# A change to a kernel

A Trainium2 kernel in Tile for eight cores. Each change is traced through the code before it is run; then its result is given, and at the end why.

## The inputs

From the reference program:

~~~python
kernel_name = 'mk_metaformer_d1_conv_nchw128_r4_de9199'
_drawn_inputs = setup_float32
def setup_float32(seed: int=0):
    np.random.seed(seed)
    _w = jnp.asarray
    def _rec_inputs():
        import jax
        import jax.numpy as jnp
        _gk = jax.random.key(0)
        x = -7.109e-05 + 0.9999 * jax.random.normal(jax.random.fold_in(_gk, 1), (8, 32, 64, 64), jnp.float32)
        return x
    x = _rec_inputs()
    def _L0_conv_setup():
        import jax, jax.numpy as jnp
        import numpy as np
        HEADS = 4
        DIM_HEAD = 32
        LN_EPS = 1e-05
        key = jax.random.key(0)
        k1, k2, k3 = jax.random.split(key, 3)
        B, C, T, F = (8, 32, 64, 64)
        hidden = HEADS * DIM_HEAD
        x = jax.random.normal(k1, (B, C, T, F), dtype=jnp.float32)
        w_qkv = jax.random.normal(k2, (hidden * 3, C), dtype=jnp.float32) * (1.0 / np.sqrt(C))
        b_qkv = jnp.zeros((hidden * 3,), dtype=jnp.float32)
        w_out = jax.random.normal(k3, (C, hidden), dtype=jnp.float32) * (1.0 / np.sqrt(hidden))
        b_out = jnp.zeros((C,), dtype=jnp.float32)
        g_ln = jnp.ones((C,), dtype=jnp.float32)
        return {'x': x, 'w_qkv': w_qkv, 'b_qkv': b_qkv, 'w_out': w_out, 'b_out': b_out, 'g_ln': g_ln}
    _L0_conv_all = _L0_conv_setup()
    _L0_conv_in = {k: v for k, v in _L0_conv_all.items() if k in ('w_qkv', 'b_qkv', 'w_out', 'b_out', 'g_ln')}
    del _L0_conv_all
    def _L0_ffn_setup():
        import jax, jax.numpy as jnp
        import numpy as np
        B, N, D, C, E, K = (8, 2048, 32, 32, 8, 2)
        key = jax.random.key(0)
        k0, k1, k2 = jax.random.split(key, 3)
        x = jax.random.normal(k0, (B, N, D), dtype=jnp.float32)
        router_w = jax.random.normal(k1, (D, E), dtype=jnp.float32) * 0.05
        router_b = jnp.zeros((E,), dtype=jnp.float32)
        expert_w = jax.random.normal(k2, (E, D, C), dtype=jnp.float32) * (1.0 / np.sqrt(D))
        expert_b = jnp.zeros((E, C), dtype=jnp.float32)
        return {'x': x, 'router_w': router_w, 'router_b': router_b, 'expert_w': expert_w, 'expert_b': expert_b}
    _L0_ffn_all = _L0_ffn_setup()
    _L0_ffn_in = {k: v for k, v in _L0_ffn_all.items() if k in ('router_w', 'router_b', 'expert_w', 'expert_b')}
    del _L0_ffn_all
    return {'x': x, 'L0_conv_w_qkv': _L0_conv_in['w_qkv'], 'L0_conv_b_qkv': _L0_conv_in['b_qkv'], 'L0_conv_w_out': _L0_conv_in['w_out'], 'L0_conv_b_out': _L0_conv_in['b_out'], 'L0_conv_g_ln': _L0_conv_in['g_ln'], 'L0_ffn_router_w': _L0_ffn_in['router_w'], 'L0_ffn_router_b': _L0_ffn_in['router_b'], 'L0_ffn_expert_w': _L0_ffn_in['expert_w'], 'L0_ffn_expert_b': _L0_ffn_in['expert_b']}
def setup_float32(seed=0):
    import zlib
    import numpy as np
    out = dict(_drawn_inputs(seed))
    spreads = {'L0_conv_b_qkv': (0.0, 2.0),
     'L0_conv_b_out': (0.0, 0.1),
     'L0_conv_g_ln': (1.0, 0.2),
     'L0_ffn_router_b': (0.0, 0.1),
     'L0_ffn_expert_b': (0.0, 0.1)}
    factors = {'L0_conv_w_qkv': 8.0, 'L0_conv_w_out': 8.0}
    for name, (base, spread) in spreads.items():
        noise = np.random.default_rng([zlib.crc32(name.encode()), seed]).standard_normal(out[name].shape)
        drawn = base * np.exp(spread * noise) if base else spread * noise
        out[name] = jnp.asarray(drawn.astype(out[name].dtype))
    for name, factor in factors.items():
        out[name] = (out[name] * factor).astype(out[name].dtype)
    return out
def setup_inputs():
    return {k: jnp.asarray(v).astype(jnp.bfloat16) for k, v in setup_float32(0).items()}
~~~

## The kernel

This version passes the check below. Lines that stand in the diff are not repeated here, as marked.

~~~python
import numpy as np
import ml_dtypes
import concourse.bass as bass
from concourse import mybir
from concourse.libnrt import logical_to_physical_core_id, PhysicalAddress
from concourse.replica_groups import get_dma_mask_from_physical
F32 = mybir.dt.float32
F32R = mybir.dt.float32r
BF = mybir.dt.bfloat16
I32 = mybir.dt.int32
ACT = mybir.ActivationFunctionType
ALU = mybir.AluOpType
AX = mybir.AxisListType
ENG = mybir.EngineType
LN_EXP_SET = 6
NORM2_LIMIT = 160.0
def input_shard_spec():
    return {"x": (("core_a", "core_b", "hbm"), None, None, None)}
def kernel(tc, ins, outs):
    nc = tc.nc
    x_d = ins["x"]
    wqkv, bqkv = ins["L0_conv_w_qkv"], ins["L0_conv_b_qkv"]
    wout, bout, gln = ins["L0_conv_w_out"], ins["L0_conv_b_out"], ins["L0_conv_g_ln"]
    rw, rb = ins["L0_ffn_router_w"], ins["L0_ffn_router_b"]
    ew, eb = ins["L0_ffn_expert_w"], ins["L0_ffn_expert_b"]
    out = outs[0]
    p = np.arange(128)
    eye = np.eye(128)
    bdg = (p[:, None] // 32 == p[None, :] // 32).astype(np.float64)
    cen = eye - bdg / 32.0
    gm = (p[:, None] // 32 == np.arange(4)[None, :]).astype(np.float64)
    z = np.zeros((128, 44))
    for i in range(44):
        if i % 16 >= 12:
            z[:, i] = gm[:, i % 16 - 12]
    last = (p % 32 == 31).astype(np.float64)[:, None]
    sel = np.zeros((128, 4, 128))
    for t in range(4):
        for g in range(4):
# ... lines 40 to 52 stand in the diff
        nc.vector.memset(wz[:], 0.0)
        xv = x_d[:, :, :, :].rearrange("b c (g t) f -> (b g) c (t f)", g=4)
        x = P.tile([128, 1024], BF, name="x")
        cb = P.tile([128, NCB], BF, name="cb")
        nc.sync.dma_start(out=x[:, 0:512], in_=xv[:, :, 0:512])
        nc.scalar.dma_start(out=cb[:], in_=cb_d[:, :])
        wb3 = P.tile([128, 3, 33], BF, name="wb3")
        nc.sync.dma_start(out=x[:, 512:1024], in_=xv[:, :, 512:1024])
        nc.scalar.dma_start(out=wb3[:, :, 0:32], in_=wqkv[:, :].rearrange("(s p) c -> p s c", s=3))
        nc.sync.dma_start(out=wb3[:, :, 32:33], in_=bqkv[:].rearrange("(s p) -> p s", s=3).unsqueeze(2))
        won = P.tile([32, 128], BF, name="won")
        nc.sync.dma_start(out=won[:], in_=wout[:, :])
        sel = P.tile([128, 4, 128], BF, name="sel")
        nc.sync.dma_start(out=sel[:].rearrange("p a b -> p (a b)"), in_=se_d[:, :])
# ... lines 67 to 72 stand in the diff
        rwr = P.tile([128, 8], BF, name="rwr")
        nc.sync.dma_start(out=rwr[:], in_=rw[:, :].unsqueeze(0).to_broadcast([4, 32, 8]))
        rbt = P.tile([128, 8], BF, name="rbt")
        nc.sync.dma_start(out=rbt[:], in_=rb[:].unsqueeze(0).to_broadcast([128, 8]))
        ebr = P.tile([32, 32], BF, name="ebr")
        nc.sync.dma_start(out=ebr[:], in_=eb[:, :].unsqueeze(0).to_broadcast([4, 8, 32]))
        ewr = P.tile([128, 8, 32], BF, name="ewr")
        for g in range(4):
            nc.gpsimd.dma_start(out=ewr[32 * g:32 * g + 32, :, :], in_=ew[:, :, :].rearrange("e d c -> d e c"))
        eps1 = P.tile([128, 1], F32, name="eps1")
        nc.vector.memset(eps1[:], 1e-6)
        eps2 = P.tile([128, 1], F32, name="eps2")
        nc.vector.memset(eps2[:], 1e-5)
        onec = P.tile([128, 1], BF, name="onec")
        nc.vector.memset(onec[:], 1.0)
        xt = P.tile([128, 32, 32], BF, name="xt")
# ... lines 89 to 107 stand in the diff
        nc.tensor.matmul(vas[0], bdgb, sq[:, parts[0]], start=True, stop=True)
        nc.tensor.matmul(xcs[2][:], cenb, x[:, parts[2]], start=True, stop=True)
        nc.tensor.matmul(vas[1], bdgb, sq[:, parts[1]], start=True, stop=True)
        nc.vector.tensor_copy(wr[:], wb3[:, 0:2, 0:32].unsqueeze(2).to_broadcast([128, 2, 4, 32]))
        tp = PC.tile([128, 2, 128], BF, name="pt")
        for i in range(2):
            nc.tensor.transpose(tp[:, i, :], wr[:, i].rearrange("p g c -> p (g c)"), ident)
# ... lines 115 to 121 stand in the diff
            nc.scalar.activation(ln[:], vas[i], ACT.Ln, bias=eps1[:, 0:1])
            rs = W.tile([128, w], F32, name="rs%d" % w)
            nc.scalar.activation(rs[:], ln[:], ACT.Exp, scale=-0.5)
            if i == 0:
                nc.vector.tensor_copy(wT[:], tp[:])
            if i == 1:
                bqf = P.tile([128, 1], F32, name="bqf")
                nc.vector.tensor_copy(bqf[:], wb3[:, 0, 32:33])
            nc.vector.tensor_tensor(xl[:, s], xcs[i][:, 0:w], rs[:], ALU.mult)
        wqT, wkT = wT[:, 0, :], wT[:, 1, :]
        bocg = P.tile([128, 1], F32, name="bocg")
        boc = bocg[:, 0:1]
        glf = P.tile([128, 1], F32, name="glf")
        wvr = P.tile([128, 4, 32], BF, name="wvr")
        gx = P.tile([128, 4, 33], BF, name="gx")
        nc.gpsimd.tensor_copy(gx[:, :, 32:33], lastb.unsqueeze(1).to_broadcast([128, 4, 1]))
        nc.gpsimd.tensor_tensor(wvr[:, :, 0:31], wb3[:, 2, 0:31].unsqueeze(1).to_broadcast([128, 4, 31]),
# ... lines 139 to 162 stand in the diff
        wos = P.tile([128, 1], F32, name="wos")
        woc = P.tile([128, 32], F32, name="woc")
        wom = P.tile([128, 4, 32], BF, name="wom")
        rk = P.tile([128, 1], F32, name="rk")
        mo = P.tile([128, 32], BF, name="mo")
        def grp(g):
            return slice(32 * g, 32 * g + 32)
        def true_max():
            ones = P.tile([128, 128], BF, name="ones")
            nc.vector.memset(ones[:], 1.0)
            mk8 = P.tile([128, 8], F32, name="mk8")
            for g in range(4):
                for h in range(2):
                    kc = PB.tile([128, 512], F32, name="b")
                    nc.tensor.matmul(kc[:], wkT[grp(g), :], xl[grp(g), halves[h]], start=True, stop=True)
                    nc.vector.reduce_max(mk8[:, 2 * g + h:2 * g + h + 1], kc[:], AX.X)
            mk = P.tile([128, 1], BF, name="mk")
            nc.vector.reduce_max(mk[:], mk8[:], AX.X)
            mkp = PB.tile([1, 128], F32, name="b")
            nc.tensor.matmul(mkp[:], mk[:], ident, start=True, stop=True)
            nmk = P.tile([128, 128], BF, name="nmk")
            nc.vector.memset(nmk[:], 0.0)
            nc.vector.tensor_scalar(nmk[0:1, :], mkp[:], -1.0, None, ALU.mult)
            bqp = PB.tile([1, 128], BF, name="b")
            nc.tensor.transpose(bqp[:], wb3[:, 0, 32:33], ident)
            bqr = P.tile([128, 128], BF, name="bqr")
            nc.vector.memset(bqr[:], 0.0)
            nc.vector.tensor_copy(bqr[0:1, :], bqp[:])
            mq = P.tile([128, 8, 4, 4], BF, name="mq")
            nmq = P.tile([128, 1024], BF, name="nmq")
            nc.vector.memset(nmq[:], 0.0)
            for hh in range(2):
                for g in range(4):
                    qp = PB.tile([128, 4, 128], F32, name="b")
                    nc.tensor.matmul(qp[:], ones[:], bqr[:].unsqueeze(1).to_broadcast([128, 4, 128]), start=True, stop=False)
                    for t in range(4):
                        b = 128 * (4 * hh + t)
                        nc.tensor.matmul(qp[:, t, :], xl[grp(g), b:b + 128], wqT[grp(g), :], start=False, stop=t == 3)
                    nc.vector.reduce_max(mq[:, 4 * hh:4 * hh + 4, g, :], qp[:].rearrange("p t (h d) -> p t h d", d=32), AX.X)
            for h in range(2):
                mqp = PB.tile([16, 512], BF, name="b")
                for t in range(4):
                    nc.tensor.transpose(mqp[:, 128 * t:128 * t + 128],
                                        mq[:, 4 * h + t].rearrange("p g h -> p (g h)"), ident)
                nc.vector.tensor_scalar(nmq[0:16, halves[h]], mqp[:], -1.0, None, ALU.mult)
            return ones, nmk, nmq
        def q_exp(h, g2, nmq):
            s = halves[h]
            qc = PA.tile([128, 2, 512], F32, name="a")
            if nmq is not None:
                for i in range(2):
                    nc.tensor.matmul(qc[:, i, :], sel[:, 2 * g2 + i, :], nmq[:, s], start=True, stop=False)
            for i in range(2):
                g = 2 * g2 + i
# ... lines 217 to 223 stand in the diff
                                     qe[:, g, 512 * h + 128 * t:512 * h + 128 * t + 128], start=t == 0, stop=t == 3)
            return sp
        def q_ln(sp):
            lq = W.tile([128, 128], F32, name="lq")
            nc.scalar.activation(lq[:], sp[:], ACT.Ln)
            return lq
        def q_recip(lq):
            rq = W.tile([128, 128], BF, name="rq")
            nc.scalar.activation(rq[:], lq[:], ACT.Exp, scale=-1.0)
            return rq
        def q_spread(g2, rq):
            rp = PA.tile([128, 2, 512], F32, name="a")
            for t in range(4):
                for i in range(2):
                    g = 2 * g2 + i
                    nc.tensor.matmul(rp[:, i, 128 * t:128 * t + 128], sel[grp(g), t, :], rq[grp(g), :], start=True, stop=True)
            return rp
        def q_spread1(g2, rq):
            rp = [PB.tile([128, 512], F32, name="b") for _ in range(2)]
            for t in range(4):
                for i in range(2):
                    g = 2 * g2 + i
                    nc.tensor.matmul(rp[i][:, 128 * t:128 * t + 128], sel[grp(g), t, :], rq[grp(g), :], start=True, stop=True)
            return rp
        def q_norm1(h, g, rp):
            nc.vector.tensor_tensor(qn[:, g, halves[h]], rp[:], qe[:, g, halves[h]], ALU.mult)
        def q_norm(h, g2, rp):
            g = slice(2 * g2, 2 * g2 + 2)
            nc.vector.tensor_tensor(qn[:, g, halves[h]], rp[:], qe[:, g, halves[h]], ALU.mult)
        def k_exp(hh, g2, shift):
            kp = PA.tile([128, 2, 4, 128], F32, name="a")
            if shift is not None:
                ones, nmk = shift
                for i in range(2):
                    nc.tensor.matmul(kp[:, i], ones[:], nmk[:].unsqueeze(1).to_broadcast([128, 4, 128]), start=True, stop=False)
            for t in range(4):
                b = 128 * (4 * hh + t)
                for i in range(2):
                    g = 2 * g2 + i
                    nc.tensor.matmul(kp[:, i, t, :], xl[grp(g), b:b + 128], wkT[grp(g), :],
                                     start=shift is None, stop=shift is None or t == 3)
            ke = W.tile([128, 2, 4, 128], BF, name="ke")
            nc.scalar.activation(ke[:], kp[:], ACT.Exp)
            return ke
        def k_sums(pt, hh, g2, ke):
            for t in range(4):
                for i in range(2):
                    j = (2 * t + i) % 4
                    first = hh == 0 and g2 == 0 and t < 2
                    end = hh == 1 and g2 == 1 and t >= 2
                    nc.tensor.matmul(pt[grp(j), :], xt[:, 16 * hh + 4 * t + 2 * g2 + i, :], ke[:, i, t, :], start=first, stop=end)
        wsq = P.tile([128, 2, 33], BF, name="wsq")
        wsf = P.tile([128, 2, 33], F32, name="wsf")
        wn2 = P.tile([128, 2], F32, name="wn2")
        bad = P.tile([128, 2], BF, name="bad")
        flag = P.tile([1, 1], I32, name="flag")
        def bound():
            nc.vector.tensor_tensor(wsq[:], wb3[:, 0:2, :], coef, ALU.mult)
            nc.vector.tensor_tensor(wsf[:], wsq[:], wb3[:, 0:2, :], ALU.mult)
            nc.vector.reduce_sum(wn2[:], wsf[:], AX.X)
            nc.vector.tensor_scalar(bad[:], wn2[:], NORM2_LIMIT, None, ALU.is_ge)
            bdp = PB.tile([1, 1], F32, name="b")
            nc.tensor.matmul(bdp[:], onec[:], bad[:, 0:1], start=True, stop=False)
            nc.tensor.matmul(bdp[:], onec[:], bad[:, 1:2], start=False, stop=True)
            nc.vector.tensor_scalar(flag[:], bdp[:], 0.0, None, ALU.is_gt)
        def attention(shifts, first):
            shift, nmq = shifts
            q_exp(0, 0, nmq)
            q_exp(0, 1, nmq)
            if first:
                xtp = PC.tile([128, 32, 32], BF, name="pt")
                for t in range(4):
                    nc.tensor.transpose(xtp[:, 4 * t:4 * t + 4, :].rearrange("p g c -> p (g c)"),
                                        xl[:, 128 * t:128 * t + 128], ident)
                nc.vector.tensor_copy(xt[:, 0:16, 0:31], xtp[:, 0:16, 0:31])
            ke00 = k_exp(0, 0, shift)
            if first:
                for t in range(4, 8):
                    nc.tensor.transpose(xtp[:, 4 * t:4 * t + 4, :].rearrange("p g c -> p (g c)"),
                                        xl[:, 128 * t:128 * t + 128], ident)
                nc.vector.tensor_copy(xt[:, 16:32, 0:31], xtp[:, 16:32, 0:31])
                wtp = PB.tile([128, 32], BF, name="b")
                nc.tensor.transpose(wtp[:], won[:], ident[0:32, 0:32])
            ke01 = k_exp(0, 1, shift)
            sp = q_sums(0)
            lq = q_ln(sp)
            rq = q_recip(lq)
            if first:
                nc.vector.reduce_sum(wos[:], wtp[:], AX.X)
                nc.vector.tensor_scalar(wos[:], wos[:], -1.0 / 32.0, None, ALU.mult)
                nc.vector.tensor_scalar(woc[:], wtp[:], wos[:, 0:1], 32.0 ** -0.5 / 4096.0, ALU.add, ALU.mult)
                nc.vector.tensor_tensor(wom[:], woc[:].unsqueeze(1).to_broadcast([128, 4, 32]),
                                        gmb.unsqueeze(2).to_broadcast([128, 4, 32]), ALU.mult)
            pt = PC.tile([128, 128], F32, name="pt")
# ... lines 318 to 345 stand in the diff
            q_exp(1, 1, nmq)
            nc.vector.reciprocal(rk[:], mp[:, 32:33])
            nc.vector.tensor_scalar(mo[:], mp[:, 0:32], rk[:, 0:1], None, ALU.mult)
        attention((None, None), True)
        need = nc.values_load(flag[0:1, 0:1], engines=(ENG.PE, ENG.Activation, ENG.DVE), min_val=0, max_val=1)
        with tc.If(need, preferred_fallthrough_block=False):
# ... lines 352 to 365 stand in the diff
                    nc.tensor.matmul(self.op[grp(g), :], mo[:], qn[:, g, self.s], start=True, stop=True)
            def square2(self):
                self.sq2 = W.tile([128, 512], BF, name="sq2")
                nc.scalar.activation(self.sq2[:], self.op[:], ACT.Square, bias=boc)
            def var2(self):
                self.va = PB.tile([128, 512], F32, name="b")
                nc.tensor.matmul(self.va[:], bdgb, self.sq2[:], start=True, stop=True)
            def ln2(self):
                self.ln = W.tile([128, 512], F32, name="ln512")
                nc.scalar.activation(self.ln[:], self.va[:], ACT.Ln, bias=eps2[:, 0:1])
            def exp2(self):
                self.rs = W.tile([128, 512], F32, name="rs512")
                nc.scalar.activation(self.rs[:], self.ln[:], ACT.Exp, scale=-0.5)
            def norm2(self):
                nc.vector.scalar_tensor_tensor(tmp[:, self.s], self.op[:], boc, self.rs[:], ALU.add, ALU.mult)
            def center(self):
                self.tc = PB.tile([128, 512], F32, name="b")
                nc.tensor.matmul(self.tc[:], cenb, x[:, self.s], start=True, stop=False)
                nc.tensor.matmul(self.tc[:], cgr[:], tmp[:, self.s], start=False, stop=True)
# ... lines 385 to 400 stand in the diff
                self.r3 = W.tile([128, 4, 4], F32, name="r3")
                nc.scalar.activation(self.r3[:], l3[:], ACT.Exp, scale=-0.5)
            def experts(self, u):
                y = [PA.tile([128, 2, 2, 256], F32, name="a") for _ in range(2)]
# ... lines 405 to 412 stand in the diff
                nc.scalar.copy(ys[:, k:k + 2].rearrange("p t (g c) -> p g t c", g=4)[:, 2 * g2:2 * g2 + 2], y[:])
            def scores(self):
                lr = W.tile(G, F32, name="lr")
                nc.vector.tensor_tensor(lr[:], self.lv[:, :, 0:32].rearrange("p t (g e) -> p t g e", e=8),
                                        self.r3[:].unsqueeze(3).to_broadcast(G), ALU.mult)
                self.lg = W.tile(G, F32, name="lg")
                nc.vector.tensor_tensor(self.lg[:], lr[:], rbt[:].unsqueeze(1).unsqueeze(2).to_broadcast(G), ALU.add)
            def tops(self):
                self.mx = W.tile([128, 4, 4, 8], F32, name="mx")
                for t in range(4):
                    for g in range(4):
                        nc.vector.max(self.mx[:, t, g, :], self.lg[:, t, g, :])
            def shifted(self):
                m1, m2 = self.mx[:, :, :, 0:1], self.mx[:, :, :, 1:2]
                self.dd = W.tile([128, 4, 4, 9], F32, name="dd")
                nc.vector.tensor_tensor(self.dd[:, :, :, 8:9], m2, m1, ALU.subtract)
                nc.vector.tensor_tensor(self.dd[:, :, :, 0:8], self.lg[:], m1.to_broadcast(G), ALU.subtract)
                self.k2 = W.tile(G, F32, name="k2")
                nc.vector.tensor_tensor(self.k2[:], self.lg[:], m2.to_broadcast(G), ALU.is_ge)
            def exps(self):
                self.ex = W.tile([128, 4, 4, 9], F32, name="ex")
                nc.scalar.activation(self.ex[:], self.dd[:], ACT.Exp)
            def gates(self):
# ... lines 436 to 456 stand in the diff
        class Chunk:
            def __init__(self, s):
                self.s, self.w = s, s.stop - s.start
            def residual(self):
# ... lines 461 to 468 stand in the diff
                    nc.tensor.matmul(self.fp[:, 128 * i:128 * i + 128], zt[:, k, :].rearrange("p (m e) -> p m e", e=8)[:, :, e],
                                     ident, start=False, stop=last and e == 7)
            def finish(self):
# ... lines 472 to 559 stand in the diff
            for arm in tc.SwitchCoreId([ENG.Pool], n=128):
                rank = arm.logical % 8
                base = arm.logical - rank
                me = arm.pa.phys
                if rank:
                    to = logical_to_physical_core_id(base)
                    pa = PhysicalAddress.from_phys(to)
                    for i in range(len(chunks)):
                        cc.remote_dma(recv[i][:, rank, :], fin[i][:], remote_sem=cc.sems[i], pid=pa.pnc,
                                      routing_id=pa.rid, dma_engine_mask=get_dma_mask_from_physical(me, to))
                else:
                    n = sum(bin(get_dma_mask_from_physical(logical_to_physical_core_id(base + r), me)).count("1")
                            for r in range(1, 8))
                    cc.wait_entry_barrier(synchronizes=[r[:] for r in recv])
                    for i in range(len(chunks)):
                        cc.wait_inc(cc.sems[i], n, acquire=[recv[i][:]])
        ov = out[:, :, :, :].rearrange("b c (g t) f -> g c b (t f)", g=4)
        with tc.If(pid == 0):
            for i, s in enumerate(chunks):
                nc.sync.dma_start(out=ov[:, :, 0, s], in_=fin[i][:])
                for g in range(4):
                    nc.sync.dma_start(out=ov[g, :, 1:8, s], in_=recv[i][grp(g), 1:8, :])
~~~

## The check

Each version is built for the chip and then run in the instruction-level simulator with its race detector on. The run must end, and the outputs must be finite and agree with the reference within bounds. A version can fail by a data race, a semaphore race, a deadlock, NaN or inf, wrong values, a read of memory that it has not written, or a refusal by the build. The simulator fills memory that was never written with NaN and refuses most reads of bytes that still belong to an earlier tile. Tile gives a tile its slot at its first write; tiles of one tag take their slots in the order in which the code first writes them, while other ready work may be reordered; a deadlock over slots is found when the kernel is built.

## Change 1, to the kernel above

~~~diff
--- before.py
+++ after.py
@@ -40,13 +40,14 @@
             sel[32 * g + 4 * t + p // 32, t, p] = 1.0
     coef = np.ones((128, 2, 33))
     coef[:, 0, 32], coef[:, 1, 32] = 6.0 / 38.4, 0.0
-    consts = np.concatenate([cen, bdg / 32.0, eye, gm, z, last, coef.reshape(128, 66)], axis=1)
+    egm = (p[:, None] // 8 == np.arange(4)[None, :]).astype(np.float64)
+    consts = np.concatenate([cen, bdg / 32.0, eye, gm, z, last, coef.reshape(128, 66), egm], axis=1)
     NCB = consts.shape[1]
     cb_d = nc.inline_tensor(consts.astype(ml_dtypes.bfloat16), name="cst_b")
     se_d = nc.inline_tensor(sel.reshape(128, 512).astype(ml_dtypes.bfloat16), name="cst_e")
     with tc.sbuf_pool(name="per", bufs=1) as P, tc.sbuf_pool(name="wk", bufs=3) as W, \
-            tc.psum_pool(name="pa", bufs=2) as PA, tc.psum_pool(name="pb", bufs=3) as PB, \
-            tc.psum_pool(name="pc", bufs=1) as PC:
+            tc.psum_pool(name="pa", bufs=2) as PA, tc.psum_pool(name="pb", bufs=2) as PB, \
+            tc.psum_pool(name="pc", bufs=1) as PC, tc.psum_pool(name="pd", bufs=1) as PD:
         nc.scalar.add_instruction(mybir.InstLoadActFuncSet(
             name=nc.get_next_instruction_name(), act_func_set_id=LN_EXP_SET, ins=[], outs=[]))
         wz = P.tile([128, 512], BF, name="wz")
@@ -67,6 +68,7 @@
         cenb, bdgb, ident = (cb[:, 128 * i:128 * i + 128] for i in range(3))
         gmb, zb, lastb = cb[:, 384:388], cb[:, 388:432], cb[:, 432:433]
         coef = cb[:, 433:499].rearrange("p (s c) -> p s c", s=2)
+        egmb = cb[0:32, 499:503]
         bog = P.tile([128, 2], BF, name="bog")
         nc.sync.dma_start(out=bog[:, 0:1], in_=bout[:].unsqueeze(0).unsqueeze(2).to_broadcast([4, 32, 1]))
         nc.sync.dma_start(out=bog[:, 1:2], in_=gln[:].unsqueeze(0).unsqueeze(2).to_broadcast([4, 32, 1]))
@@ -89,19 +91,22 @@
         nc.gpsimd.memset(xt[:, :, 31:32], 1.0)
         order = tc.manual_schedule(engines={ENG.PE, ENG.Activation, ENG.DVE})
         order.__enter__()
-        wd = PA.tile([128, 1024], F32, name="a")
-        for _ in range(5):
-            nc.tensor.matmul(wd[:, 0:512], wz[:, 0:128], wz[:], start=True, stop=True)
+        wd = PD.tile([128, 512], F32, name="wd")
+        def warm(n):
+            for _ in range(n):
+                nc.tensor.matmul(wd[:], wz[:, 0:128], wz[:], start=True, stop=True)
+        warm(5)
         xl = P.tile([128, 1024], BF, name="xl")
         wT = P.tile([128, 2, 128], BF, name="wT")
         wr = P.tile([128, 2, 4, 32], BF, name="wr")
         halves = [slice(0, 512), slice(512, 1024)]
         parts = [slice(0, 256), slice(256, 512), slice(512, 1024)]
         sq = P.tile([128, 1024], BF, name="sq")
-        xcs = [PB.tile([128, 512], F32, name="b") for _ in range(3)]
+        xcs = [PB.tile([128, 512], F32, name="b") for _ in range(2)]
         va0 = PA.tile([128, 2, 512], F32, name="a")
         va1 = PA.tile([128, 1024], F32, name="a")
         vas = [va0[:, 0, 0:256], va0[:, 1, 0:256], va1[:, 0:512]]
+        xcs.append(va1[:, 512:1024])
         for i in range(2):
             nc.tensor.matmul(xcs[i][:, 0:256], cenb, x[:, parts[i]], start=True, stop=True)
             nc.scalar.activation(sq[:, parts[i]], xcs[i][:, 0:256], ACT.Square)
@@ -115,7 +120,9 @@
         xcb = P.tile([128, 512], BF, name="xcb")
         nc.vector.tensor_copy(xcb[:], xcs[2][:])
         nc.vector.tensor_tensor(sq[:, parts[2]], xcb[:], xcb[:], ALU.mult)
+        warm(4)
         nc.tensor.matmul(vas[2], bdgb, sq[:, parts[2]], start=True, stop=True)
+        warm(5)
         for i, s in enumerate(parts):
             w = s.stop - s.start
             ln = W.tile([128, w], F32, name="ln%d" % w)
@@ -139,24 +146,22 @@
                                 wb3[:, 2, 31:32].unsqueeze(1).to_broadcast([128, 4, 31]), ALU.subtract)
         nc.gpsimd.tensor_copy(wvr[:, :, 31:32], wb3[:, 2, 32:33].unsqueeze(1).to_broadcast([128, 4, 1]))
         nc.gpsimd.tensor_copy(glf[:], bog[:, 1:2])
+        rww = P.tile([128, 288], BF, name="rww")
+        nc.gpsimd.tensor_tensor(rww[:, 0:32].rearrange("p (g e) -> p g e", g=4), rwr[:].unsqueeze(1).to_broadcast([128, 4, 8]),
+                                gmb.unsqueeze(2).to_broadcast([128, 4, 8]), ALU.mult)
+        nc.gpsimd.tensor_copy(rww[:, 32:288].rearrange("p (o e) -> p o e", e=8), ewr[:].rearrange("p e o -> p o e"))
         cgr = P.tile([128, 128], F32R, name="cgr")
         nc.gpsimd.tensor_scalar(cgr[:], cenb, glf[:, 0:1], None, ALU.mult)
         gmn = P.tile([128, 4], BF, name="gmn")
         nc.gpsimd.tensor_scalar(gmn[:], gmb, 1.0 / 32.0, None, ALU.mult)
-        rwb = P.tile([128, 4, 8], F32R, name="rwb")
-        nc.gpsimd.tensor_tensor(rwb[:], rwr[:].unsqueeze(1).to_broadcast([128, 4, 8]),
-                                gmb.unsqueeze(2).to_broadcast([128, 4, 8]), ALU.mult)
-        wall = P.tile([128, 32, 8], F32R, name="wall")
-        nc.gpsimd.tensor_copy(wall[:], ewr[:].rearrange("p e o -> p o e"))
         dgr = P.tile([128, 128], F32R, name="dgr")
         nc.gpsimd.tensor_scalar(dgr[:], ident, glf[:, 0:1], None, ALU.mult)
-        gmt = P.tile([32, 4], BF, name="gmt")
-        nc.gpsimd.tensor_copy(gmt[:], ident[0:32, 0:32].rearrange("p (g e) -> p g e", e=8)[:, :, 0])
-        for i in range(1, 8):
-            nc.gpsimd.tensor_tensor(gmt[:], gmt[:], ident[0:32, 0:32].rearrange("p (g e) -> p g e", e=8)[:, :, i], ALU.add)
         ebd = P.tile([32, 4, 32], BF, name="ebd")
         nc.gpsimd.tensor_tensor(ebd[:], ebr[:].unsqueeze(1).to_broadcast([32, 4, 32]),
-                                gmt[:].unsqueeze(2).to_broadcast([32, 4, 32]), ALU.mult)
+                                egmb.unsqueeze(2).to_broadcast([32, 4, 32]), ALU.mult)
+        cwx = P.tile([128, 288], BF, name="cwx")
+        cwl = P.tile([128, 32], BF, name="cwl")
+        cwt = P.tile([128, 288], F32R, name="cwt")
         qe = P.tile([128, 4, 1024], BF, name="qe")
         qn = P.tile([128, 4, 1024], BF, name="qn")
         pts = P.tile([128, 128], BF, name="pts")
@@ -217,7 +222,7 @@
                 nc.tensor.matmul(qc[:, i, :], wqT[grp(g), :], xl[grp(g), s], start=nmq is None, stop=True)
             nc.scalar.activation(qe[:, 2 * g2:2 * g2 + 2, s], qc[:], ACT.Exp, bias=bqf[:, 0:1])
         def q_sums(h):
-            sp = PB.tile([128, 128], F32, name="b")
+            sp = (PC.tile([128, 128], F32, name="pt") if h else PB.tile([128, 128], F32, name="b"))
             for t in range(4):
                 for g in range(4):
                     nc.tensor.matmul(sp[grp(g), :], zb[:, 12 - 4 * t:44 - 4 * t],
@@ -318,28 +323,30 @@
             k_sums(pt, 0, 0, ke00)
             if first:
                 bound()
-            ke10 = k_exp(1, 0, shift)
-            ra, rb = q_spread1(0, rq)
-            if first:
                 gxp = PB.tile([128, 128], F32, name="b")
                 nc.tensor.matmul(gxp[:], wvr[:].rearrange("p j c -> p (j c)"), wom[:].rearrange("p h c -> p (h c)"), start=True, stop=True)
                 nc.vector.tensor_copy(gx[:, :, 0:32], gxp[:].rearrange("p (h c) -> p h c", h=4))
+                cwp = PB.tile([128, 288], F32, name="b")
+                nc.tensor.matmul(cwp[:], cenb, rww[:], start=True, stop=True)
+                nc.vector.tensor_copy(cwx[:], cwp[:])
+                nc.vector.tensor_tensor(cwl[:], cwp[:, 0:32], cwx[:, 0:32], ALU.subtract)
+                nc.vector.tensor_scalar(cwt[:], cwp[:], glf[:, 0:1], None, ALU.mult)
+                bp = PB.tile([128, 1], F32, name="b")
+                nc.tensor.matmul(bp[:], cenb, bog[:, 0:1], start=True, stop=True)
+                nc.vector.tensor_copy(bocg[:, 0:1], bp[:])
+            ke10 = k_exp(1, 0, shift)
+            ra, rb = q_spread1(0, rq)
             k_sums(pt, 0, 1, ke01)
             q_norm1(0, 0, ra)
             q_norm1(0, 1, rb)
             ke11 = k_exp(1, 1, shift)
             ra, rb = q_spread1(1, rq)
-            if first:
-                bp = PB.tile([128, 1], F32, name="b")
-                nc.tensor.matmul(bp[:], cenb, bog[:, 0:1], start=True, stop=True)
             k_sums(pt, 1, 0, ke10)
             q_norm1(0, 2, ra)
             q_exp(1, 0, nmq)
             k_sums(pt, 1, 1, ke11)
             nc.vector.tensor_copy(pts[:], pt[:])
             q_norm1(0, 3, rb)
-            if first:
-                nc.vector.tensor_copy(bocg[:, 0:1], bp[:])
             mp = PB.tile([128, 33], F32, name="b")
             for h in range(4):
                 nc.tensor.matmul(mp[grp(h), :], pts[:, grp(h)], gx[:, h, :], start=True, stop=True)
@@ -352,14 +359,13 @@
             ones, nmk, nmq = true_max()
             attention(((ones, nmk), nmq), False)
         tmp = P.tile([128, 1024], F32R, name="tmp")
-        tcs = P.tile([128, 1024], F32R, name="tcs")
         gT = P.tile([32, 1024], BF, name="gT")
         ys = P.tile([128, 8, 1024], BF, name="ys")
         zt = P.tile([128, 8, 1024], BF, name="zt")
         G = [128, 4, 4, 8]
         class Half:
-            def __init__(self, h):
-                self.h, self.s = h, halves[h]
+            def __init__(self, h, eng):
+                self.h, self.s, self.eng = h, halves[h], eng
             def proj(self):
                 self.op = PB.tile([128, 512], F32, name="b")
                 for g in range(4):
@@ -385,16 +391,16 @@
             def square3(self):
                 self.sq3 = W.tile([128, 512], BF, name="sq3")
                 nc.scalar.activation(self.sq3[:], self.tc[:], ACT.Square)
-            def keep(self):
-                nc.vector.tensor_copy(tcs[:, self.s], self.tc[:])
             def logits(self):
                 self.lv = PC.tile([128, 4, 36], F32, name="pt")
                 for t in range(4):
-                    c = slice(128 * t, 128 * t + 128)
-                    nc.tensor.matmul(self.lv[:, t, 32:36], self.sq3[:, c], gmn[:], start=True, stop=True)
+                    c = slice(512 * self.h + 128 * t, 512 * self.h + 128 * t + 128)
+                    nc.tensor.matmul(self.lv[:, t, 0:32], x[:, c], cwx[:, 0:32], start=True, stop=False)
+                    nc.tensor.matmul(self.lv[:, t, 0:32], x[:, c], cwl[:], start=False, stop=False)
+                    nc.tensor.matmul(self.lv[:, t, 0:32], tmp[:, c], cwt[:, 0:32], start=False, stop=True)
+            def var3(self):
                 for t in range(4):
-                    b = slice(512 * self.h + 128 * t, 512 * self.h + 128 * t + 128)
-                    nc.tensor.matmul(self.lv[:, t, 0:32], tcs[:, b], rwb[:].rearrange("p g e -> p (g e)"), start=True, stop=True)
+                    nc.tensor.matmul(self.lv[:, t, 32:36], self.sq3[:, 128 * t:128 * t + 128], gmn[:], start=True, stop=True)
             def dev3(self):
                 l3 = W.tile([128, 4, 4], F32, name="l3")
                 nc.scalar.activation(l3[:], self.lv[:, :, 32:36], ACT.Ln, bias=eps2[:, 0:1])
@@ -405,8 +411,10 @@
                 for k in range(2):
                     for g in range(4):
                         b = 512 * self.h + 128 * (2 * u + k)
-                        nc.tensor.matmul(y[g // 2][:, g % 2, k, :], tcs[grp(g), b:b + 128],
-                                         wall[grp(g)].rearrange("p o e -> p (o e)"), start=True, stop=True)
+                        nc.tensor.matmul(y[g // 2][:, g % 2, k, :], x[grp(g), b:b + 128], cwx[grp(g), 32:288], start=True, stop=False)
+                    for g in range(4):
+                        b = 512 * self.h + 128 * (2 * u + k)
+                        nc.tensor.matmul(y[g // 2][:, g % 2, k, :], tmp[grp(g), b:b + 128], cwt[grp(g), 32:288], start=False, stop=True)
                 return y
             def copy(self, u, g2, y):
                 k = 4 * self.h + 2 * u
@@ -436,21 +444,21 @@
                 dn = W.tile([128, 4, 4], F32, name="dn")
                 nc.vector.tensor_scalar(dn[:], self.ex[:, :, :, 8], 1.0, None, ALU.add)
                 em = W.tile(G, F32, name="em")
-                nc.vector.tensor_tensor(em[:], self.ex[:, :, :, 0:8], self.k2[:], ALU.mult)
+                self.eng.tensor_tensor(em[:], self.ex[:, :, :, 0:8], self.k2[:], ALU.mult)
                 nc.vector.reciprocal(dn[:], dn[:])
                 dr = W.tile([128, 4, 4], F32, name="dr")
                 nc.vector.tensor_tensor(dr[:], dn[:], self.r3[:], ALU.mult)
                 self.gr = W.tile(G, BF, name="gr")
                 nc.vector.tensor_tensor(self.gr[:], em[:], dr[:].unsqueeze(3).to_broadcast(G), ALU.mult)
                 self.gt = W.tile(G, BF, name="gt")
-                nc.gpsimd.tensor_tensor(self.gt[:], em[:], dn[:].unsqueeze(3).to_broadcast(G), ALU.mult)
+                self.eng.tensor_tensor(self.gt[:], em[:], dn[:].unsqueeze(3).to_broadcast(G), ALU.mult)
             def times(self, t, eng):
                 k = 4 * self.h + t
                 eng.tensor_tensor(zt[:, k, :].rearrange("p (g o e) -> p g o e", g=4, e=8),
                                   ys[:, k, :].rearrange("p (g o e) -> p g o e", g=4, e=8),
                                   self.gr[:, t].unsqueeze(2).to_broadcast([128, 4, 32, 8]), ALU.mult)
             def turn(self):
-                self.gtp = PB.tile([32, 512], BF, name="b")
+                self.gtp = PC.tile([32, 512], BF, name="pt")
                 for t in range(4):
                     nc.tensor.transpose(self.gtp[:, 128 * t:128 * t + 128], self.gt[:, t].rearrange("p g e -> p (g e)"), ident)
                 nc.scalar.copy(gT[:, self.s], self.gtp[:])
@@ -461,8 +469,8 @@
                 self.fp = PB.tile([128, self.w], F32, name="b")
                 nc.tensor.matmul(self.fp[:], ident, x[:, self.s], start=True, stop=False)
                 nc.tensor.matmul(self.fp[:], dgr[:], tmp[:, self.s], start=False, stop=False)
-            def bias(self):
-                nc.tensor.matmul(self.fp[:], ebd[:].rearrange("p g c -> p (g c)"), gT[:, self.s], start=False, stop=False)
+            def bias(self, last=False):
+                nc.tensor.matmul(self.fp[:], ebd[:].rearrange("p g c -> p (g c)"), gT[:, self.s], start=False, stop=last)
             def add(self, i, last=False):
                 k = self.s.start // 128 + i
                 for e in range(8):
@@ -472,88 +480,98 @@
                 f = P.tile([128, self.w], BF, name="fin%d" % self.s.start)
                 nc.scalar.copy(f[:], self.fp[:])
                 return f
-        chunks = [slice(0, 512), slice(512, 768), slice(768, 1024)]
+        chunks = [slice(256 * i, 256 * i + 256) for i in range(4)]
         recv = [P.tile([128, 8, c.stop - c.start], BF, name="recv%d" % c.start) for c in chunks]
-        A, B = Half(0), Half(1)
-        X, Y, Z = (Chunk(c) for c in chunks)
+        A, B = Half(0, nc.gpsimd), Half(1, nc.vector)
+        C = [Chunk(c) for c in chunks]
         A.proj()
         A.square2()
         sp = q_sums(1)
+        warm(2)
         A.var2()
         lq = q_ln(sp)
+        A.ln2()
         rq = q_recip(lq)
-        A.ln2()
         A.exp2()
+        warm(1)
         r0 = q_spread(0, rq)
         r1 = q_spread(1, rq)
+        A.norm2()
+        warm(3)
         q_norm(1, 0, r0)
-        A.norm2()
         A.center()
         A.square3()
-        A.keep()
+        A.logits()
         q_norm(1, 1, r1)
-        A.logits()
+        warm(1)
+        A.var3()
         A.dev3()
+        y0 = A.experts(0)
+        warm(1)
         B.proj()
+        A.copy(0, 0, y0[0])
+        A.scores()
         B.square2()
+        A.tops()
         B.var2()
-        ya, yb = A.experts(0)
-        A.scores()
-        A.tops()
         B.ln2()
+        A.copy(0, 1, y0[1])
+        y1 = A.experts(1)
+        warm(2)
         B.exp2()
         A.shifted()
         A.exps()
-        A.copy(0, 0, ya)
         B.norm2()
         B.center()
+        B.logits()
+        B.square3()
         A.gates()
-        A.copy(0, 1, yb)
-        ya, yb = A.experts(1)
-        B.square3()
-        B.keep()
+        B.var3()
+        B.dev3()
         A.times(0, nc.vector)
-        A.times(1, nc.gpsimd)
-        A.copy(1, 0, ya)
-        B.logits()
-        B.dev3()
-        A.copy(1, 1, yb)
-        A.turn()
-        A.times(2, nc.vector)
-        A.times(3, nc.vector)
-        ya, yb = B.experts(0)
-        X.residual()
-        X.add(0)
-        X.add(2)
-        X.bias()
-        X.add(3)
-        X.add(1, True)
+        A.times(1, nc.vector)
+        A.copy(1, 0, y1[0])
+        A.copy(1, 1, y1[1])
+        y0 = B.experts(0)
+        warm(2)
+        C[0].residual()
+        C[0].add(0)
         B.scores()
         B.tops()
-        B.copy(0, 0, ya)
-        B.copy(0, 1, yb)
-        ya, yb = B.experts(1)
+        C[0].add(1)
+        A.turn()
+        B.copy(0, 0, y0[0])
+        C[0].bias(True)
         B.shifted()
         B.exps()
-        B.copy(1, 0, ya)
-        B.copy(1, 1, yb)
+        fin = [C[0].finish()]
+        A.times(2, nc.gpsimd)
+        B.copy(0, 1, y0[1])
+        y1 = B.experts(1)
+        A.times(3, nc.vector)
+        C[1].residual()
+        C[1].bias()
+        C[1].add(1)
         B.gates()
-        fin = [X.finish()]
+        C[1].add(0, True)
+        B.copy(1, 0, y1[0])
         B.times(0, nc.vector)
+        B.copy(1, 1, y1[1])
         B.times(1, nc.vector)
-        B.times(3, nc.gpsimd)
+        fin.append(C[1].finish())
         B.times(2, nc.vector)
+        B.times(3, nc.vector)
+        C[2].residual()
+        C[2].add(0)
         B.turn()
-        Y.residual()
-        Z.residual()
-        Y.add(0)
-        Y.bias()
-        Y.add(1, True)
-        Z.bias()
-        Z.add(0)
-        fin.append(Y.finish())
-        Z.add(1, True)
-        fin.append(Z.finish())
+        C[2].add(1)
+        C[2].bias(True)
+        C[3].residual()
+        C[3].bias()
+        C[3].add(0)
+        fin.append(C[2].finish())
+        C[3].add(1, True)
+        fin.append(C[3].finish())
         order.__exit__(None, None, None)
         pid = nc.sync.partition_id()
         with tc.collective(replica_groups=[list(range(8))], shared_outs=[r[:] for r in recv], sems=len(chunks)) as cc:
~~~

### Trace

1. Hunks in order.
 - Constants: `egm` (4 columns) is appended. PSUM becomes `pa` 2, `pb` 2, `pc` 1, `pd` 1.
 - `egmb = cb[0:32, 499:503]`.
 - `wd` moves to PD with `warm(n)`; `xcs[2]` becomes `va1[:, 512:1024]`; more warm matmuls follow.
 - Setup: `rww`, `cwx`, `cwl`, `cwt` replace `rwb`, `wall`, `gmt`.
 - `q_sums(1)` takes tag "pt".
 - Attention: `gxp`, `cwp` and `bp` come before `k_exp(1,0)`.
 - `tcs` and `keep` go; `logits` and `experts` use x and tmp directly; `var3` is split off; `em` and `gt` go to `self.eng`; `gtp` moves to "pt".
 - Four chunks of 256, with a new issue order.

2. PSUM size. Tag "a" is [128,1024] F32, 4 KiB, two banks, times 2 = 4 banks. "b" is 2, "pt" 1, "wd" 1 (512 F32 = 2 KiB). The total is 8 banks of 8, exactly full. `cwp` [128,288] is 1152 B, one bank.

3. Constant columns: 3·128 = 384, gm to 388, z to 432, last to 433, coef to 499, egm to 503. On rows 0..31, `p // 8 == g` is what the removed `gmt` sum over the identity gave. `NCB` is taken from the array's shape, so the `cb` load covers it.

4. Opening phase. `vas[2]` is va1 columns 0:512 (one bank) and `xcs[2]` is 512:1024 (the next). Does `start=True` for `vas[2]` wipe `xcs[2]`? The Trainium skill's PSUM page says first_mm clears bits, not data, and only in the output's own bank. Both are single matmuls in separate banks, so nothing is lost. `xcs[2][:]` and `xcs[i][:, 0:w]` are valid slices of a 512-wide view. The "a" tiles are first written as va0 (`vas[0]`), then va1 (`xcs[2]`). va1's last reader is the i=2 multiply into `xl`, issued on DVE before `q_exp(0,1)` needs the slot.

5. `wd` has its own bank, is written only by PE from `wz` (memset beforehand), and is never read. Several warm calls sit between matmul groups; none touches another bank.

6. Tag "b", two slots, first pass of attention: xcs0, xcs1, wtp, sp, bdp, gxp, cwp, bp, ra, rb, ra', rb', mp. For each, the release of the tile two places earlier is enough, and "needs" below means that.
 - bdp needs wtp, read by `reduce_sum` and the `woc` line, issued earlier on DVE.
 - gxp needs sp, read by `q_ln`. cwp needs bdp, read by `flag`. bp needs gxp, read by the `gx` copy.
 - ra needs cwp, whose three DVE readers precede. rb needs bp, read by the `bocg` copy, now moved before it.
 - ra' and rb' need `q_norm1(0,0)` and `q_norm1(0,1)`, both issued before `q_spread1(1)`. mp needs `q_norm1(0,2)`, also earlier.
 No cycle here. In the conditional branch, `true_max` holds one "b" tile at a time, and ra and rb are the only pair live together.

7. New operands. `rww[:,0:32]` and `rww[:,32:288]` are both written by Pool from SBUF (`rwr`, `gmb`, `ewr`): 32 + 256 = 288, no gap. `cwx` copies all of `cwp`. `cwl` subtracts with one PSUM input and one SBUF input; the Vector engine allows at most one tensor input from PSUM. `cwt` scales by `glf`, written by Pool in setup. `cwt` is F32R and meets F32R `tmp`; `cwx` and `cwl` are BF and meet BF `x`.

8. Algebra. The old centre is cenᵀx + (diag(g)·cen)ᵀtmp, and its product with R is xᵀ(cen·R) + tmpᵀ(diag(g)·cen·R). cen is symmetric, so `cwp` is cen·R; `cwx` serves x and `cwt` = g·cwp serves tmp. cen is block diagonal in blocks of 32, so slicing `cwx[grp(g), 32:288]` keeps each expert product inside its group. Is rounding `cwx` to BF harmful? Router columns get the residue through `cwl`, about 16 bits in all. Expert columns lose about 2⁻⁹ relative on weights feeding a BF output; there the loss is comparable to other BF roundings (`ys`, `gr`, `zt`). A top-two flip needs a near tie and the router path stays fine-grained, so a residual risk is small.

9. Accumulation in `experts`. y is [128,2,2,256] F32: index g%2 selects a bank, k a half. For k=0, four starts go to four distinct banks (g=0..3), then four accumulates follow. For k=1, `start=True` clears the whole bank's bits, but the k=0 half has already received both terms. Each bank is written by one row tile only (the same g), so the different-row-tile collision does not arise.

10. Accumulation in `logits`. For t=0 the three matmuls run start, add, add; then t=1 starts and clears bits, after t=0 is complete. `var3` then uses `start=True` on columns 32:36, after all logits groups have ended; logits data stay. `dev3` and `scores` read columns all written.

11. Tag "pt", one slot: pt, sp(1), lv(A), lv(B), gtp(A), gtp(B). sp(1) waits for the `pts` copy. lv(A) waits for `q_ln`, issued before `A.logits`. lv(B) waits for `A.dev3` and `A.scores`, both before `B.logits`. gtp(A) waits for `B.dev3` and `B.scores`; `A.turn` comes after `B.tops`. gtp(B) waits for A's `gT` copy. Each release is issued earlier.

12. Tag "b" in the halves: mp, opA, vaA, tcA, opB, vaB, tcB, C0, C1, C2, C3.
 - vaA needs mp (`mo`); tcA takes vaA's slot (`A.ln2`, before `A.center`); opB takes opA's (`A.norm2`).
 - vaB needs tcA: with `keep` gone the printed reader is `square3`, issued before. tcB takes vaB's slot (`B.ln2`, before).
 - C0 takes opB's slot and C1 tcB's, both long read. C2 needs C0's finish, and C3 needs C1's finish; both precede.

13. Tag "a": r0, r1, A.y0 pair, A.y1 pair, B.y0 pair, B.y1 pair. `q_norm(1,1)` precedes `A.experts(0)`; `A.copy(0,1)` precedes `A.experts(1)`; `A.copy(1,1)` precedes `B.experts(0)`; `B.copy(0,1)` precedes `B.experts(1)`. Engine cycle test on the tightest spot: ACT's first `finish` waits for PE `C[0].bias`, which waits for `A.turn`'s ACT copy, which is earlier on ACT. `A.turn` waits for `B.scores`, which on DVE precedes `B.shifted`. No loop.

14. Data for chunks. C[0] (k=0,1) uses `times(0)`, `times(1)`; C[1] (k=2,3) uses `times(2)` on Pool and `times(3)`; C[2] is k=4,5; C[3] is k=6,7. All writers precede in code. `gT` is written by each `turn` before its `bias`. Every `fp` column receives `residual` with start first. Moving `em` to Pool reads only SBUF `ex` and `k2`, so the PSUM ban does not apply.

15. Exchange. `recv`, `fin`, `sems=len(chunks)` and the output loop all follow the four chunks; `cc.sems[i]` and `recv[i]` remain one per chunk, 256·4 = 1024 columns.

16. Forecast: no fault was found. The riskiest new access is B's `lv` over the sole "pt" slot, closed by `A.scores()` standing before `B.logits()`. Next is the `k=1` start in `experts`, closed by the accumulate loop nested inside `k`. What remains is numerical slack from the BF `cwx`.

Verdict before the run: it passes the check (chance of passing: 85 in 100).

### Result

The version passed the check.

## Why change 1 passed

A near version deadlocked:

~~~text
concourse.bass_interp.DeadlockException: Deadlock detected!
Tile b_348 (needed by I-349, InstMatmult from kernel.py::330) is waiting for a slot of tag 'b' (without tag= or offset=, a tile's tag is its name) of pool 'pb' (bufs=2); all of that tag's slots are held by b_338, b_339.
If the tiles on a line above must be live at the same time, raise bufs= for their tag or give some of them another tag.
Core 0, ins I-350, InstTensorCopy from kernel.py::331 deadlocked waiting for instruction I-349, InstMatmult from kernel.py::330 to complete in instruction I-350
[cut]
~~~

From that version to this one:

~~~diff
--- before.py
+++ after.py
@@ -324,7 +324,4 @@
             if first:
                 bound()
-            ke10 = k_exp(1, 0, shift)
-            ra, rb = q_spread1(0, rq)
-            if first:
                 gxp = PB.tile([128, 128], F32, name="b")
                 nc.tensor.matmul(gxp[:], wvr[:].rearrange("p j c -> p (j c)"), wom[:].rearrange("p h c -> p (h c)"), start=True, stop=True)
@@ -335,4 +332,9 @@
                 nc.vector.tensor_tensor(cwl[:], cwp[:, 0:32], cwx[:, 0:32], ALU.subtract)
                 nc.vector.tensor_scalar(cwt[:], cwp[:], glf[:, 0:1], None, ALU.mult)
+                bp = PB.tile([128, 1], F32, name="b")
+                nc.tensor.matmul(bp[:], cenb, bog[:, 0:1], start=True, stop=True)
+                nc.vector.tensor_copy(bocg[:, 0:1], bp[:])
+            ke10 = k_exp(1, 0, shift)
+            ra, rb = q_spread1(0, rq)
             k_sums(pt, 0, 1, ke01)
             q_norm1(0, 0, ra)
@@ -340,7 +342,4 @@
             ke11 = k_exp(1, 1, shift)
             ra, rb = q_spread1(1, rq)
-            if first:
-                bp = PB.tile([128, 1], F32, name="b")
-                nc.tensor.matmul(bp[:], cenb, bog[:, 0:1], start=True, stop=True)
             k_sums(pt, 1, 0, ke10)
             q_norm1(0, 2, ra)
@@ -349,6 +348,4 @@
             nc.vector.tensor_copy(pts[:], pt[:])
             q_norm1(0, 3, rb)
-            if first:
-                nc.vector.tensor_copy(bocg[:, 0:1], bp[:])
             mp = PB.tile([128, 33], F32, name="b")
             for h in range(4):
~~~

The riskiest place is the tag "b", cut to two slots, around `ra, rb = q_spread1(0, rq)`. Those two tiles fill both slots, and only `q_norm1(0, 0, ra)` and `q_norm1(0, 1, rb)` on VectorE release them.

In the near version `gxp` came between. Its matmul needed a third "b" slot, and the `gx` copy of `gxp` stood before both `q_norm1` calls in VectorE's fixed order. The matmul waited for a release that lay behind its own reader. The message fits this: `b_348` waits, `b_338` and `b_339` hold all slots, and the TensorCopy I-350 waits for the Matmult I-349. That these are `gxp`, `ra`, `rb` and the `gx` copy is read from the code.

In the passing version `gxp`, `cwp` and `bp` are made and read before `q_spread1(0, rq)`. `cwp` is freed by its three VectorE readers and `bp` by the `bocg` copy, so both slots become free for `ra` and `rb` without any later instruction. The original kernel had `gxp` between too, but `bufs=3` gave it a third slot.

The deciding rule comes from the code's issue order and the message: a tile beyond `bufs` must wait for a release that does not depend on it.

On a chip. No chip run of this version is shown, and a pass in the simulator leaves that open.

The trace in hindsight. The forecast was right. Step 6 decided it: it walks the "b" tiles in order and closes `ra` and `rb` with the readers of `cwp` and with the `bocg` copy "now moved before it". That is the place where the near version deadlocked.



Step 11 starts its "pt" list at `pt` and leaves out the earlier `tp` and `xtp`, whose copies into `wT` and `xt` are issued before the next tile. Step 8's view that the bfloat16 `cwx` loss is comparable to other roundings was an estimate; the pass does not measure that loss and shows only that the outputs stayed within the bounds for these inputs in the simulator. The remaining order doubts in steps 12 and 13 are settled for the build by the pass.

To carry over. When a pool's `bufs` is cut under a manual schedule, walk that tag's tiles in first-write order and check that each slot's last reader does not sit, on its engine, behind a reader of the tile waiting for that slot.
